# A change to a kernel

A Trainium2 kernel in Tile for eight cores. Each change is traced through the code before it is run; then its result is given, and at the end why.

## The inputs

From the reference program:

~~~python
kernel_name = 'mk_conv_preact_d2_conv_nchw512_2547f3'
~~~

The reference program's inputs, by name, type and shape, before any split over the cores:

~~~text
x: bfloat16 [4, 512, 64, 64]
L0_conv_norm_g: bfloat16 [512]
L0_conv_norm_b: bfloat16 [512]
L0_conv_in_proj_w: bfloat16 [512, 128]
L0_conv_conv_w: bfloat16 [256, 4]
L0_conv_conv_b: bfloat16 [256]
L0_conv_x_proj_w: bfloat16 [40, 256]
L0_conv_dt_proj_w: bfloat16 [256, 8]
L0_conv_dt_proj_b: bfloat16 [256]
L0_conv_A_log: bfloat16 [256, 16]
L0_conv_D_param: bfloat16 [256]
L0_conv_out_proj_w: bfloat16 [128, 256]
L0_conv_proj_w: bfloat16 [512, 512]
L0_conv_proj_b: bfloat16 [512]
L0_conv_skip_scale: bfloat16 [1]
L1_conv_w_qkv: bfloat16 [1536, 512]
L1_conv_b_qkv: bfloat16 [1536]
L1_conv_w_out: bfloat16 [512, 512]
L1_conv_b_out: bfloat16 [512]
~~~

## The kernel

This version passes the check below.

~~~python
import concourse.bass as bass
from concourse import mybir
F32 = mybir.dt.float32
BF = mybir.dt.bfloat16
A = mybir.AluOpType
AF = mybir.ActivationFunctionType
AX = mybir.AxisListType
GROUPS = [list(range(8))]
NB, L, BLK, NBLK, CH, NCH, CT, NS = 4, 4096, 1024, 4, 2048, 2, 256, 16
TT = BLK // 128
WAIT = 6
VMUL = (2, 6)
EXPSET = "natural_log_exp_and_others"
def input_shard_spec():
    return {}
def kernel(tc, ins, outs):
    with tc.manual_schedule(engines={mybir.EngineType.Activation, mybir.EngineType.DVE, mybir.EngineType.Pool, mybir.EngineType.SP}):
        _kernel(tc, ins, outs)
def _kernel(tc, ins, outs):
    nc = tc.nc
    from contextlib import ExitStack
    with ExitStack() as es:
        wp = es.enter_context(tc.tile_pool(name="wp", bufs=1))
        sp = es.enter_context(tc.tile_pool(name="sp", bufs=1))
        pp = es.enter_context(tc.psum_pool(name="pp", bufs=1))
        _body(tc, nc, ins, outs[0], wp, sp, pp)
def _body(tc, nc, ins, out, wp, sp, pp):
    v, s, g, t, sy = nc.vector, nc.scalar, nc.gpsimd, nc.tensor, nc.sync
    xv = ins["x"][:, :, :, :].rearrange("b c h w -> b c (h w)")
    ov = out[:, :, :, :].rearrange("b c h w -> b c (h w)")
    pid = sy.partition_id()
    hoff = (pid & 1) * 128
    ooff = 128 - hoff
    def W(shape, name, dt=BF):
        return wp.tile(shape, dt, name=name)
    def S(shape, name, bufs=1, dt=BF, tag=None):
        return sp.tile(shape, dt, name=name, tag=tag or name, bufs=bufs)
    wide = [True]
    turn = [0, 0]
    RING = ("m", "hp", "la", "m", "hp", "lb")
    def bank(tag, shape=(128, 512), dt=F32):
        if wide[0]:
            turn[0] += 1
            tag = RING[turn[0] % len(RING)]
        return pp.tile(list(shape), dt, name=tag, tag=tag, bufs=1 if tag[0] == "l" else 2)
    def M():
        return bank("m")
    def MB():
        return bank("m", (128, 8, 128), BF)
    def LM(lane):
        return bank("l" + lane)
    def LMB(lane):
        return bank("l" + lane, (128, 8, 128), BF)
    def evict(dst, src, func=AF.Copy, bias=None):
        turn[1] += 1
        if wide[0] and turn[1] % 2:
            if func == AF.Relu:
                v.tensor_scalar(dst, src, 0.0, None, A.max)
            elif func == AF.Identity:
                v.tensor_scalar(dst, src, bias, None, A.add)
            else:
                v.tensor_copy(dst, src)
        elif func == AF.Identity:
            s.activation(dst, src, func, bias=bias)
        else:
            s.activation(dst, src, func)
    def tok_load(b, tag="xt", bufs=2):
        xt = S([128, 4, NCH, CT], "xt", bufs, tag=tag)
        for k in range(NCH):
            src = xv[b].rearrange("(ck p) l -> p ck l", p=128)
            sy.dma_start(out=xt[:, :, k, :], in_=src[:, :, bass.ds(pid * CT + k * CH, CT)])
        return xt
    xts = {0: tok_load(0)}
    busy, silu_now = [False], [False]
    def exp_set():
        while silu_now[0]:
            yield
    def exchange(stream, full, pairs, **how):
        full = full if isinstance(full, list) else [full]
        if stream != "a":
            yield 2
        while busy[0]:
            yield
        busy[0] = True
        with tc.collective(replica_groups=GROUPS, shared_outs=full, sems=1, stream=stream) as cc:
            yield
            inc = 0
            for dst, src in pairs:
                inc += cc.remote_dma_broadcast_einops(dst, src, remote_sem=cc.sems[0], exact_deps=True, **how)
            cc.wait_inc(cc.sems[0], inc, acquire=full)
        if stream == "o":
            yield 2
        busy[0] = False
    GATHER = dict(repeat="R p f -> S p R f")
    SCATTER = dict(rearrange="R p S i -> S p R i")
    def moments(my, st6):
        mv = S([128, 4, 2], "mv", 1, F32)
        for ck in range(4):
            v.bn_aggr(mv[:, ck, :], st6[:, ck].rearrange("p a b -> p (a b)"))
        sq = S([128, 4], "sq4", 1, F32)
        v.tensor_tensor(sq[:], mv[:, :, 0], mv[:, :, 0], A.mult)
        v.tensor_copy(my[:, :, 0], mv[:, :, 0])
        v.tensor_tensor(my[:, :, 1], sq[:], mv[:, :, 1], A.add)
    def group_affine(my, m, nm, lane):
        sg = S([128, 8, m * 8], "sg" + nm, 1, F32)
        yield from exchange(lane, sg[:], [(sg[:], my[:].rearrange("p m a b -> p (m a b)"))], **GATHER)
        if nm == "y" and wide[0]:
            after(sg[0:1, 0, 0:8], 16)
            for _ in range(18):
                t.matmul(warm[0][:], idn[:], x1s[NB - 1][:, 0:2, 1, :], start=True, stop=True, skip_group_check=True)
        yield WAIT
        yield "F"
        ps = LM(lane)
        for r in range(8):
            t.matmul(ps[:, 0 : m * 8], gm[:], sg[:, r, :], start=r == 0, stop=r == 7)
        yield
        gs = S([128, m, 4, 2], "gs" + nm, 1, F32)
        v.tensor_copy(gs[:], ps[:, 0 : m * 8].rearrange("p (m a b) -> p m a b", m=m, b=2))
        ab = S([128, m, 2, 4], "ab" + nm, 2 if nm == "y" else 1, F32)
        var = S([128, m, 4], "var" + nm, 1, F32)
        v.tensor_tensor(var[:], gs[:, :, :, 0], gs[:, :, :, 0], A.mult)
        v.tensor_tensor(var[:], gs[:, :, :, 1], var[:], A.subtract)
        yield 1
        yield from exp_set()
        s.activation(var[:], var[:], AF.Ln, bias=eps5[:, 0:1])
        s.activation(ab[:, :, 0, :], var[:], AF.Exp, scale=-0.5)
        yield 4
        v.scalar_tensor_tensor(ab[:, :, 1, :], gs[:, :, :, 0], -1.0, ab[:, :, 0, :], A.mult, A.mult)
        return ab
    def tok_stats(my, xt3):
        st6 = S([128, 4, 1, 6], "st6", 1, F32)
        for ck in range(4):
            v.bn_stats(st6[:, ck, 0, :], xt3[:, ck, :])
        moments(my, st6)
    abx = {}
    def xstats():
        my = S([128, NB - 1, 4, 2], "my3", 1, F32)
        for b in range(1, NB):
            xt = tok_load(b, "a4", 1) if b > 1 else tok_load(b)
            xts.setdefault(b, xt) if b == 1 else None
            yield 2
            tok_stats(my[:, b - 1], xt[:].rearrange("p c k i -> p c (k i)"))
            yield
        ab = yield from group_affine(my, NB - 1, "x3", "a")
        for b in range(1, NB):
            abx[b] = ab[:, b - 1]
    xns, xncs = {}, {}
    def front(b):
        if b not in xts:
            xts[b] = tok_load(b)
            yield 2
        xt = xts[b]
        xt3 = xt[:].rearrange("p c k i -> p c (k i)")
        if b == 0:
            my = S([128, 1, 4, 2], "myx", 1, F32)
            tok_stats(my[:, 0], xt3)
            abx[0] = (yield from group_affine(my, 1, "x", "a"))[:, 0]
        ab = abx[b]
        xf = S([128, 4, 512], "xf", tag="a4")
        for ck in range(4):
            v.tensor_scalar(xf[:, ck, :], xt3[:, ck, :], ab[:, 0, ck : ck + 1], ab[:, 1, ck : ck + 1], A.mult, A.add)
        yield
        yield "F"
        pm = LM("a")
        for ck in range(4):
            t.matmul(pm[:], ones[:], xf[:, ck, :], start=ck == 0, stop=ck == 3)
        yield
        mb = S([128, 512], "mb")
        s.activation(mb[:], pm[:], AF.Copy)
        var = S([128, 512], "varx", 1, F32, tag="a2")
        s.activation(var[:], pm[:], AF.Square)
        xd = S([128, 4, 2, 512], "xd", 2)
        for ck in range(4):
            v.tensor_tensor(xd[:, ck, 1, :], xf[:, ck, :], xf[:, ck, :], A.mult)
        yield
        yield "F"
        pe = LM("a")
        for ck in range(4):
            t.matmul(pe[:], ones[:], xd[:, ck, 1, :], start=ck == 0, stop=ck == 3)
        v.tensor_tensor(xf[:], xf[:], mb[:].unsqueeze(1).broadcast_to([128, 4, 512]), A.subtract)
        yield
        v.tensor_tensor(var[:], pe[:], var[:], A.subtract)
        yield
        yield from exp_set()
        s.activation(var[:], var[:], AF.Ln, bias=eps5[:, 0:1])
        rs = S([128, 512], "rs", tag="mb")
        s.activation(rs[:], var[:], AF.Exp, scale=-0.5)
        yield 3
        v.tensor_tensor(xf[:], xf[:], rs[:].unsqueeze(1).broadcast_to([128, 4, 512]), A.mult)
        yield
        for ck in range(4):
            v.tensor_scalar(xd[:, ck, 0, :], xf[:, ck, :], ngf[:, ck : ck + 1], nbf[:, ck : ck + 1], A.mult, A.add)
        if b == 0:
            v.tensor_copy(xd[:, :, 1, :], xd[:, :, 0, :])
        else:
            yield
            s.activation(xd[:, :, 1, :], xd[:, :, 0, :], AF.Copy)
        xns[b] = xd
        yield
        xnc = S([128, 3 + L], "xnc", 2)
        v.memset(xnc[:, 0:3], 0.0)
        dst = xnc[:, 3 : 3 + L].rearrange("p (k r i) -> p k r i", k=NCH, r=8)
        src = xd[:].rearrange("p c d (k i) -> p k (c d) i", k=NCH)
        yield from exchange("a", xnc[:], [(dst[:, k], src[:, k]) for k in range(NCH)], **SCATTER)
        xncs[b] = xnc
        yield
    front0 = front(0)
    next(front0)
    def load(shape, name, src, dt=BF):
        tl = W(shape, name, dt)
        sy.dma_start(out=tl[:], in_=src)
        return tl
    def early_load(shape, name, tag, bufs, src):
        tl = S(shape, name, bufs, tag=tag)
        sy.dma_start(out=tl[:], in_=src)
        return tl
    inw = [
        early_load([128, 128], "inw0", "ht", 4, ins["L0_conv_in_proj_w"][bass.ds(hoff, 128), :]),
        early_load([128, 128], "inw1", "ht", 4, ins["L0_conv_in_proj_w"][bass.ds(ooff, 128), :]),
        early_load([128, 128], "inwz", "ht", 4, ins["L0_conv_in_proj_w"][bass.ds(hoff + 256, 128), :]),
    ]
    offs = [hoff, ooff]
    cw = [load([128, 4], f"cw{i}", ins["L0_conv_conv_w"][bass.ds(o, 128), :]) for i, o in enumerate(offs)]
    def col(name, key, off):
        return load([128, 1], name, ins[key][bass.ds(off, 128)].unsqueeze(1))
    cb = [col(f"cb{i}", "L0_conv_conv_b", o) for i, o in enumerate(offs)]
    xp = [early_load([40, 128], f"xp{i}", "ub", 8, ins["L0_conv_x_proj_w"][:, bass.ds(o, 128)]) for i, o in enumerate(offs)]
    dtw = load([128, 8], "dtw", ins["L0_conv_dt_proj_w"][bass.ds(hoff, 128), :])
    dtb = col("dtb", "L0_conv_dt_proj_b", hoff)
    alog = load([128, 16], "alog", ins["L0_conv_A_log"][bass.ds(hoff, 128), :])
    dpar = col("dpar", "L0_conv_D_param", hoff)
    def ch4(name, key):
        return load([128, 4], name, ins[key][:].rearrange("(k p) -> p k", p=128))
    ng = ch4("ng", "L0_conv_norm_g")
    nb = ch4("nb", "L0_conv_norm_b")
    pb = ch4("pb", "L0_conv_proj_b")
    bo = ch4("bo", "L1_conv_b_out")
    bv = load([128, 4], "bv", ins["L1_conv_b_qkv"][1024:1536].rearrange("(k p) -> p k", p=128))
    skb = load([128, 1], "skb", ins["L0_conv_skip_scale"][:].unsqueeze(0).broadcast_to([128, 1]))
    bqk = W([128, 1024], "bqk")
    g.memset(bqk[:], 0.0)
    sy.dma_start(out=bqk[0:1, :], in_=ins["L1_conv_b_qkv"][0:1024].unsqueeze(0))
    opw = early_load([128, 256], "opw", "jc", 1, ins["L0_conv_out_proj_w"][:, :])
    def load_rows(key, k0=0, n=4):
        src = ins[key][:, :].rearrange("(k p) c -> p k c", p=128)
        tl = S([128, n, 512], "stg", tag="jc")
        sy.dma_start(out=tl[:], in_=src[:, k0 : k0 + n, :])
        return tl
    s.preload_act_table_set(EXPSET)
    idn = W([128, 128], "idn")
    g.memset(idn[:], 1.0)
    g.affine_select(idn[:], idn[:], pattern=[[-1, 128]], compare_op=A.is_equal, fill=0.0, base=0, channel_multiplier=1)
    ones = W([128, 128], "ones")
    g.memset(ones[:], 1.0 / 512)
    e0 = W([128, 128], "e0")
    g.memset(e0[:], 0.0)
    g.memset(e0[0:1, :], 1.0)
    gm = W([128, 128], "gm", F32)
    g.memset(gm[:], 1.0 / 128)
    gmv = gm[:].rearrange("p (a b) -> p a b", b=16)
    g.affine_select(gmv, gmv, pattern=[[-16, 8], [0, 16]], compare_op=A.is_ge, fill=0.0, base=0, channel_multiplier=1)
    g.affine_select(gmv, gmv, pattern=[[16, 8], [0, 16]], compare_op=A.is_ge, fill=0.0, base=15, channel_multiplier=-1)
    eps5 = W([128, 1], "eps5", F32)
    g.memset(eps5[:], 1e-5)
    one1 = W([128, 1], "one1", F32)
    g.memset(one1[:], 1.0)
    mt = W([128, 4, 128], "mt")
    g.memset(mt[:], 0.0)
    def f32col(name, src, n=1):
        tl = W([128, n], name, F32)
        v.tensor_copy(tl[:], src[:])
        return tl
    cwf = [f32col(f"cwf{i}", cw[i], 4) for i in range(2)]
    cbf = [f32col(f"cbf{i}", cb[i]) for i in range(2)]
    dtbf = f32col("dtbf", dtb)
    ngf, nbf = f32col("ngf", ng, 4), f32col("nbf", nb, 4)
    bof, bvf = f32col("bof", bo, 4), f32col("bvf", bv, 4)
    an = W([128, 16], "an", F32)
    s.activation(an[:], alog[:], AF.Exp)
    v.tensor_scalar(an[:], an[:], -1.0, None, A.mult)
    ddiag = W([128, 128], "ddiag")
    v.tensor_scalar(ddiag[:], idn[:], dpar[:, 0:1], None, A.mult)
    sdiag = W([128, 128], "sdiag")
    v.tensor_scalar(sdiag[:], idn[:], skb[:, 0:1], None, A.mult)
    wx, wc, xpt = [], [], []
    for hf in range(2):
        ws = S([128, 4, 128], f"ws{hf}", tag="ja" if hf else "jb")
        for j in range(4):
            v.tensor_scalar(ws[:, j, :], inw[hf][:], cwf[hf][:, j : j + 1], None, A.mult)
        ps = MB()
        for j in range(4):
            t.transpose(ps[:, j, :], ws[:, j, :], idn[:])
        tl = W([128, 4, 128], f"wx{hf}")
        v.tensor_copy(tl[:], ps[:, 0:4, :])
        wx.append(tl)
    ps = MB()
    t.transpose(ps[:, 0, :], inw[2][:], idn[:])
    for hf in range(2):
        t.transpose(ps[:, 1 + hf, 0:40], xp[hf][:], idn[0:40, 0:40])
    t.transpose(ps[0:8, 3, :], dtw[:], idn[:])
    wz = W([128, 128], "wz")
    v.tensor_copy(wz[:], ps[:, 0, :])
    for hf in range(2):
        tl = W([128, 32], f"xpt{hf}")
        v.tensor_copy(tl[:], ps[:, 1 + hf, 8:40])
        xpt.append(tl)
    dtwt = W([8, 128], "dtwt")
    v.tensor_copy(dtwt[:], ps[0:8, 3, :])
    ps = M()
    for hf in range(2):
        t.matmul(ps[:, hf * 128 : hf * 128 + 128], xp[hf][0:8, :], dtwt[:], start=True, stop=True)
    for hf in range(2):
        tl = W([128, 128], f"wc{hf}")
        v.tensor_copy(tl[:], ps[:, hf * 128 : hf * 128 + 128])
        wc.append(tl)
    opt = W([128, 2, 128], "opt")
    prt = W([128, 4, 512], "prt")
    qkt = W([128, 4, 1536], "qkt")
    wot = W([128, 4, 512], "wot")
    pbias = W([128, 4], "pbias", F32)
    def weights_job():
        yield "F"
        ps = LMB("b")
        for h in range(2):
            t.transpose(ps[:, h, :], opw[:, h * 128 : h * 128 + 128], idn[:])
        yield
        s.activation(opt[:], ps[:, 0:2, :], AF.Copy)
        def flip(dst, src, r0, o0):
            yield "F"
            ps = LMB("b")
            for o in range(2):
                for ck in range(4):
                    t.transpose(ps[:, o * 4 + ck, :], src[:, r0 + o, ck * 128 : ck * 128 + 128], idn[:])
            yield
            s.activation(dst[:, :, o0 * 128 : o0 * 128 + 256].rearrange("p c (o f) -> p o c f", o=2), ps[:].rearrange("p (o c) f -> p o c f", o=2), AF.Copy)
        raw = S([128, 4, 512], "prraw", tag="ja")
        prw = load_rows("L0_conv_proj_w")
        for o2 in range(2):
            yield from flip(raw, prw, o2 * 2, o2 * 2)
        yield "F"
        psb = LM("b")
        for ot in range(4):
            for ck in range(4):
                t.matmul(psb[:, ot : ot + 1], raw[:, ck, ot * 128 : ot * 128 + 128], nb[:, ck : ck + 1], start=ck == 0, stop=ck == 3)
        yield 3
        v.tensor_tensor(pbias[:], psb[:, 0:4], pb[:], A.add)
        gt = S([128, 4, 512], "prg", tag="jb")
        for ck in range(4):
            v.tensor_scalar(gt[:, ck, :], raw[:, ck, :], ngf[:, ck : ck + 1], None, A.mult)
        yield
        yield "F"
        psw = LM("b")
        for ck in range(4):
            t.matmul(psw[:], ones[:], gt[:, ck, :], start=ck == 0, stop=ck == 3)
        yield
        for ck in range(4):
            v.tensor_tensor(prt[:, ck, :], gt[:, ck, :], psw[:], A.subtract)
        yield
        for o2 in range(6):
            if o2 % 2 == 0:
                qkw = load_rows("L1_conv_w_qkv", o2 * 2, 4)
            yield from flip(qkt, qkw, (o2 % 2) * 2, o2 * 2)
        wow = load_rows("L1_conv_w_out")
        wo2 = S([128, 4, 512], "wo2", tag="ja")
        for o in range(4):
            s.activation(wo2[:, o, :].rearrange("q (h d) -> q h d", h=8), wow[:, o, :].rearrange("q (d h) -> q h d", h=8), AF.Copy)
        yield
        for o2 in range(2):
            yield from flip(wot, wo2, o2 * 2, o2 * 2)
    preps, bds, ready = {}, {}, set()
    def prep(b, k):
        xnc = xncs[b]
        xc = [S([128, BLK], f"xc{i}", 2 - i) for i in range(2)]
        o = k * BLK
        def fill(lhs, rhs):
            out = []
            for q in range(2):
                ps = M()
                m = len(lhs)
                for j in range(m):
                    t.matmul(ps[:], lhs[j], rhs(j, q), start=j == 0, stop=j == m - 1)
                out.append(ps)
            return out
        def half(x, q):
            return x[:, q * 512 : q * 512 + 512]
        def conv(hf):
            return fill([wx[hf][:, j, :] for j in range(4)], lambda j, q: xnc[:, o + q * 512 + j : o + q * 512 + j + 512])
        def brows():
            out = []
            for q in range(2):
                pb_ = M()
                for hf in range(2):
                    t.matmul(pb_[0:16, :], xpt[hf][:, 0:16], half(xc[hf], q), start=hf == 0, stop=hf == 1)
                out.append(pb_)
            return out
        def bstore(ps):
            br = S([16, BLK], "br")
            for q in range(2):
                s.activation(half(br, q), ps[q][0:16, :], AF.Copy)
            bd = nc.dram_tensor(f"bd{b}_{k}", [16, BLK], BF)
            return lambda: (sy.dma_start(out=bd[:, :], in_=br[:]), bd)[1]
        early = (b, k) == (0, 0)
        yield "F"
        ps = conv(0)
        yield
        for q in range(2):
            s.activation(half(xc[0], q), ps[q][:], AF.Silu, bias=cbf[0][:, 0:1])
        yield "F"
        ps = conv(1)
        yield
        for q in range(2):
            s.activation(half(xc[1], q), ps[q][:], AF.Silu, bias=cbf[1][:, 0:1])
        if early:
            bds[b, k] = bstore(brows())()
        yield "F"
        ps = fill([wz[:]], lambda j, q: xnc[:, o + q * 512 + 3 : o + q * 512 + 515])
        yield
        zs = S([128, BLK], "zs", 2)
        for q in range(2):
            s.activation(half(zs, q), ps[q][:], AF.Silu)
        s.preload_act_table_set(EXPSET)
        if not early:
            yield "F"
            ps = brows()
            yield
            store = bstore(ps)
        yield "F"
        ps = fill([wc[0][:], wc[1][:]], lambda j, q: half(xc[j], q))
        yield
        if not early:
            bds[b, k] = store()
        dt = S([128, BLK], "dt", 2, F32)
        dtx = S([128, BLK], "dtx", 2)
        for q in range(2):
            s.activation(half(dt, q), ps[q][:], AF.Exp, bias=dtbf[:, 0:1])
        yield 3
        v.tensor_scalar(dt[:], dt[:], 1e13, None, A.min)
        yield 1
        s.activation(dt[:], dt[:], AF.Ln, bias=one1[:, 0:1])
        yield 3
        for q in range(2):
            v.scalar_tensor_tensor(half(dt, q), ps[q][:], dtbf[:, 0:1], half(dt, q), A.add, A.max)
            if early:
                v.tensor_tensor(half(dtx, q), half(dt, q), half(xc[0], q), A.mult)
        ct = S([128, NS, TT], "ct", 2)
        preps[b, k] = (xc[0], zs, dt, ct, dtx)
        yield "F"
        ps = M()
        for j in range(TT):
            for hf in range(2):
                t.matmul(ps[:, j * 16 : j * 16 + 16], xc[hf][:, j * 128 : j * 128 + 128], xpt[hf][:, 16:32], start=hf == 0, stop=hf == 1)
        yield
        s.activation(ct[:], ps[:, 0 : TT * 16].rearrange("p (j n) -> p n j", n=NS), AF.Copy)
        if not early:
            g.tensor_tensor(dtx[:], dt[:], xc[0][:], A.mult)
        ready.add((b, k))
        yield
    carry = [W([128, NS], f"carry{i}") for i in range(2)]
    hts, ubs, das, dgs, hs, ys, ygs = {}, {}, {}, {}, {}, {}, {}
    steps = [(b, k, n) for b in range(NB) for k in range(NBLK) for n in range(NS)]
    def do_exp(i):
        b, k, n = steps[i]
        da = S([128, BLK], "da", 7, F32)
        s.activation(da[:], preps[b, k][2][:], AF.Exp, scale=an[:, n : n + 1])
        das[i] = da
    def do_diag(i):
        b, k, n = steps[i]
        if n % 2:
            return
        ct = preps[b, k][3]
        dg = S([128, 2, TT, 128], "dg", 3)
        g.affine_select(
            dg[:].rearrange("p c j t -> p (c j) t"),
            ct[:, n : n + 2].rearrange("p c j -> p (c j)").unsqueeze(2).broadcast_to([128, 2 * TT, 128]),
            pattern=[[0, 2 * TT], [-1, 128]], compare_op=A.is_equal, fill=0.0, base=0, channel_multiplier=1)
        dgs[i], dgs[i + 1] = dg[:, 0], dg[:, 1]
    def do_bload(i):
        b, k, n = steps[i]
        ub = ubs[i] = S([128, BLK], "ub", 8)
        sy.dma_start(out=ub[:], in_=bds[b, k][n : n + 1, :].broadcast_to([128, BLK]))
    def do_bmul(i):
        b, k, n = steps[i]
        (v if n % 8 in VMUL else g).tensor_tensor(ubs[i][:], ubs[i][:], preps[b, k][4][:], A.mult)
    def do_scan(i):
        b, k, n = steps[i]
        da, u = das.pop(i), ubs.pop(i)
        cr = carry[(b * NBLK + k) % 2][:, n : n + 1]
        h = hs[i] = S([128, BLK], "h", 4)
        v.tensor_tensor_scan(h[:], da[:], u[:], cr if k > 0 else 0.0, A.mult, A.add)
    def do_carry(i):
        b, k, n = steps[i]
        h = hs.pop(i)
        if k < NBLK - 1:
            g.tensor_copy(carry[(b * NBLK + k + 1) % 2][:, n : n + 1], h[:, BLK - 1 : BLK])
    def do_tr(i):
        h = hs[i]
        hp = pp.tile([128, TT, 128], BF, name="hp", tag="hp", bufs=2)
        for j in range(TT):
            t.transpose(hp[:, j, :], h[:, j * 128 : j * 128 + 128], idn[:])
        ht = hts[i] = S([128, TT, 128], "ht", 4)
        s.activation(ht[:], hp[:], AF.Copy)
    def do_y(i):
        b, k, n = steps[i]
        xc, zs = preps[b, k][0], preps[b, k][1]
        if n == 0:
            ys[b, k] = [pp.tile([128, 512], F32, name="y", tag="y", bufs=2) for _ in range(2)]
            for q in range(2):
                t.matmul(ys[b, k][q][:], ddiag[:], xc[:, q * 512 : q * 512 + 512], start=True, stop=False, skip_group_check=True)
        y = ys[b, k]
        ht, dg = hts.pop(i), dgs.pop(i)
        for j in range(TT):
            t.matmul(y[j // 4][:, (j % 4) * 128 : (j % 4) * 128 + 128], ht[:, j, :], dg[:, j, :], start=False, stop=n == NS - 1, skip_group_check=True)
    def do_gate(b, k):
        y, zs = ys[b, k], preps[b, k][1]
        if k % 2 == 0:
            ygs[b, k // 2] = S([128, CH], "yg", 1)
        yg = ygs[b, k // 2]
        for q in range(2):
            o = (k % 2) * BLK + q * 512
            v.tensor_tensor(yg[:, o : o + 512], y[q][:], zs[:, q * 512 : q * 512 + 512], A.mult)
        if k % 2 == 1:
            lanea.add(post1(b, k // 2))
    x1s, st6s = {}, {}
    stores, step_now, warm = [], [0], []
    seen = {BF: nc.dram_tensor("seen", [2, 8], BF), F32: nc.dram_tensor("seenf", [2, 8], F32)}
    def after(src, m):
        sy.dma_start(out=seen[src.dtype][0:1, :], in_=src)
        for _ in range(min(m, len(stores))):
            _, fn, *args = stores.pop(0)
            fn(*args)
    def post1(b, k):
        ya = S([128, 8, CT], "ya", tag="a4")
        yield from exchange("a", ya[:], [(ya[:], ygs[b, k][:].rearrange("p (r i) -> p r i", r=8))], **SCATTER)
        if (b, k) == (NB - 1, NCH - 1):
            after(ya[0:1, 0, 0:8], 9)
        yield WAIT
        xd, xt = xns[b], xts[b]
        if k == 0:
            x1s[b] = S([128, 4, NCH, CT], "x1", 2)
            st6s[b] = S([128, 4, NCH, 6], "st6y", 2, F32)
        x1 = x1s[b]
        ym = S([128, 4, CT], "ym", tag="a2")
        for c2 in range(2):
            yield "F"
            ps = LM("a")
            for cc in range(2):
                c = c2 * 2 + cc
                o = ps[:, cc * CT : cc * CT + CT]
                for h in range(2):
                    t.matmul(o, opt[:, h, :], ya[:, c * 2 + h, :], start=h == 0, stop=False)
                t.matmul(o, sdiag[:], xd[:, c, 0, k * CT : k * CT + CT], start=False, stop=True)
            yield 1 + c2
            evict(ym[:, c2 * 2 : c2 * 2 + 2, :], ps[:].rearrange("p (a b) -> p a b", a=2))
        yield 3
        sq = S([128, 4, CT], "ysq", 1)
        v.tensor_tensor(sq[:], ym[:], ym[:], A.mult)
        yield
        yield "F"
        ps = LM("a")
        for z, src in enumerate((ym, sq)):
            for c in range(4):
                t.matmul(ps[:, z * CT : z * CT + CT], ones[:], src[:, c, :], start=c == 0, stop=c == 3)
        yield
        var = S([128, CT], "vary", 1, F32)
        s.activation(var[:], ps[:, 0:CT], AF.Square)
        yield 3
        v.tensor_tensor(var[:], ps[:, CT : 2 * CT], var[:], A.subtract)
        yield
        yield from exp_set()
        s.activation(var[:], var[:], AF.Ln, bias=eps5[:, 0:1])
        s.activation(var[:], var[:], AF.Exp, scale=-0.5)
        for o2 in range(2):
            yield "F"
            ps = LM("a")
            for oo in range(2):
                ot = o2 * 2 + oo
                for ck in range(4):
                    t.matmul(ps[:, oo * CT : oo * CT + CT], prt[:, ck, ot * 128 : ot * 128 + 128], ym[:, ck, :], start=ck == 0, stop=ck == 3)
            yield 3 - 2 * o2
            tm = S([128, 2, CT], "tm", 1, F32, tag="ysq")
            v.tensor_tensor(tm[:], ps[:].rearrange("p (a b) -> p a b", a=2), var[:].unsqueeze(1).broadcast_to([128, 2, CT]), A.mult)
            for oo in range(2):
                ot = o2 * 2 + oo
                v.scalar_tensor_tensor(x1[:, ot, k, :], tm[:, oo, :], pbias[:, ot : ot + 1], xt[:, ot, k, :], A.add, A.add)
                v.bn_stats(st6s[b][:, ot, k, :], x1[:, ot, k, :])
            yield
        if k == NCH - 1:
            laneb.add(post2(b))
            if b + 2 < NB:
                lanea.add(front(b + 2))
    def post2(b):
        x13 = x1s[b][:].rearrange("p c k i -> p c (k i)")
        my = S([128, 1, 4, 2], "myy", 1, F32)
        moments(my[:, 0], st6s[b])
        ab = (yield from group_affine(my, 1, "y", "b"))[:, 0]
        xg = S([128, 4, 512], "xg", tag="ja")
        for ck in range(4):
            v.tensor_scalar(xg[:, ck, :], x13[:, ck, :], ab[:, 0, ck : ck + 1], ab[:, 1, ck : ck + 1], A.mult, A.add)
        yield
        qk = S([128, 4, 1024], "qk", tag="jc")
        for tt in range(4):
            for hf in range(2):
                yield "F"
                ps = LM("b")
                for ck in range(4):
                    t.matmul(ps[:], xg[:, ck, tt * 128 : tt * 128 + 128], qkt[:, ck, hf * 512 : hf * 512 + 512], start=ck == 0, stop=False)
                t.matmul(ps[:], e0[:], bqk[:, hf * 512 : hf * 512 + 512], start=False, stop=True)
                yield
                evict(qk[:, tt, hf * 512 : hf * 512 + 512], ps[:], AF.Relu)
        yield "F"
        ps = LM("b")
        for p in range(4):
            for tt in range(4):
                t.matmul(ps[:, p * 128 : p * 128 + 128], qk[:, tt, p * 128 : p * 128 + 128], qk[:, tt, 512 + p * 128 : 512 + p * 128 + 128], start=tt == 0, stop=tt == 3)
        yield
        kq = S([128, 4, 64], "kq", 1)
        psv = ps[:].rearrange("p (a b) -> p a b", a=4)
        evict(kq[0:64], psv[0:64, :, 0:64])
        evict(kq[64:128], psv[64:128, :, 64:128])
        kg = S([128, 8, 256], "kg", tag="jc")
        yield from exchange("b", kg[:], [(kg[:], kq[:].rearrange("p a b -> p (a b)"))], **GATHER)
        vt = S([128, 4, 512], "vt", tag="jb")
        for p in range(4):
            yield "F"
            ps = LM("b")
            for ck in range(4):
                t.matmul(ps[:], qkt[:, ck, 1024 + p * 128 : 1024 + p * 128 + 128], xg[:, ck, :], start=ck == 0, stop=ck == 3)
            yield
            evict(vt[:, p, :], ps[:], AF.Identity, bvf[:, p : p + 1])
        yield WAIT - 4
        yield "F"
        ps = LM("b")
        for r in range(8):
            t.matmul(ps[:, 0:256], idn[:], kg[:, r, :], start=r == 0, stop=r == 7)
        yield 1
        psv = ps[:, 0:256].rearrange("p (a b) -> p a b", a=4)
        n4 = S([128, 4], "n4", 2, F32)
        v.reduce_sum(n4[:], psv, axis=AX.X)
        v.tensor_scalar(n4[:], n4[:], 1e-6, None, A.add)
        v.reciprocal(n4[:], n4[:])
        for hh in range(2):
            q = slice(hh * 64, hh * 64 + 64)
            v.tensor_tensor(mt[q, :, hh * 64 : hh * 64 + 64], psv[q], n4[q].unsqueeze(2).broadcast_to([64, 4, 64]), A.mult)
        yield
        gw = S([128, 4, 512], "gw", tag="jc")
        for p in range(4):
            yield "F"
            ps = LM("b")
            t.matmul(ps[:], mt[:, p, :], wot[:, p, :], start=True, stop=True)
            yield
            evict(gw[:, p, :], ps[:])
        fin = S([128, 4, 512], "fin", tag="ja")
        last = b == NB - 1
        m = 4 if last else 2
        def store(src, ot, k, h):
            dst = ov[b, ot * 128 + h * 64 : ot * 128 + h * 64 + 64, k * CH : (k + 1) * CH].rearrange("p (r i) -> p r i", r=8)
            sy.dma_start(out=dst, in_=src)
        for ot in range(4):
            yield "F"
            ps = LM("b")
            for p in range(4):
                t.matmul(ps[:], gw[:, p, ot * 128 : ot * 128 + 128], vt[:, p, :], start=p == 0, stop=False)
            t.matmul(ps[:], idn[:], x13[:, ot, :], start=False, stop=True)
            yield
            evict(fin[:, ot, :], ps[:], AF.Identity, bof[:, ot : ot + 1])
            if last:
                ob = [S([128, 8, CT], "ob", 7, tag="da") for _ in range(NCH)]
                yield from exchange(("o", "a", "b", "o")[ot], [x[:] for x in ob], [(ob[k][:], fin[:, ot, k * CT : k * CT + CT]) for k in range(NCH)], **GATHER)
                for k in range(NCH):
                    sy.dma_start(out=ov[b, ot * 128 : ot * 128 + 128, k * CH : (k + 1) * CH].rearrange("p (r i) -> p r i", r=8), in_=ob[k][:])
            elif ot % 2:
                ob = nc.dram_tensor(f"ob{b}_{ot}", [128, 8, 1024], BF)
                yield from exchange("o", ob[:, :, :], [(ob[:, :, :], fin[:, ot - 1 : ot + 1, :].rearrange("p a b -> p (a b)"))], **GATHER)
                obv = ob[:, :, :].rearrange("p r (o k i) -> p r o k i", o=2, k=NCH)
                for o in range(2):
                    for k in range(NCH):
                        for h in range(2):
                            stores.append((step_now[0] + WAIT, store, obv[h * 64 : h * 64 + 64, :, o, k, :], ot - 1 + o, k, h))
        yield
    class Lane:
        def __init__(self, pace):
            self.pace = pace
            self.gens, self.at, self.filling = [], 0, False
        def add(self, gen):
            self.gens.append(gen)
        def _run(self, step):
            while self.gens:
                try:
                    got = next(self.gens[0])
                except StopIteration:
                    self.gens.pop(0)
                    continue
                self.filling = got == "F"
                self.at = step if self.filling else step + (got * 2 if got else self.pace)
                return
        def advance(self, step):
            if step >= self.at and not self.filling:
                self._run(step)
        def fill(self, step):
            if self.filling:
                self.filling = False
                self._run(step)
    lanea, laneb, lanep = Lane(2), Lane(1), Lane(2)
    def drain(gen):
        for _ in gen:
            pass
    drain(front0)
    drain(prep(0, 0))
    laneb.add(weights_job())
    lanea.add(xstats())
    lanea.add(front(1))
    LA, LD, LB, LU, LC = 6, 1, 7, 4, 2
    N = len(steps)
    nexp = 0
    for i in range(LB):
        do_bload(i)
    nmul = 0
    while nmul < LU:
        do_bmul(nmul)
        nmul += 1
    while nexp < LA:
        do_exp(nexp)
        nexp += 1
    for i in range(LD):
        do_diag(i)
    wide[0] = False
    for i in range(N + 3):
        n = 15
        step_now[0] = i
        if i == N + 2:
            wide[0] = True
        if i < N:
            b, k, n = steps[i]
            if n == 0:
                if k < NBLK - 1:
                    lanep.add(prep(b, k + 1))
                elif b + 1 < NB:
                    lanep.add(prep(b + 1, 0))
        silu = n in (1, 2) and lanep.gens
        silu_now[0] = bool(silu)
        laneb.pace = 2 if i < (NB - 1) * NBLK * NS else 1
        lanea.advance(2 * i)
        laneb.advance(2 * i)
        laneb.fill(2 * i)
        if LC <= i < N + LC:
            do_carry(i - LC)
        if i < N:
            do_scan(i)
            if i >= 4 and steps[i - 4][2] == NS - 1:
                do_gate(*steps[i - 4][:2])
            lanep.advance(2 * i)
            if stores and stores[0][0] <= i and i % 2 and (i < N - 12 or len(stores) > 12):
                _, fn, *args = stores.pop(0)
                fn(*args)
            if i + LD < N:
                do_diag(i + LD)
            for _ in range(2):
                if nmul <= min(i + LU, N - 1) and steps[nmul][:2] in ready:
                    do_bmul(nmul)
                    nmul += 1
            if i + LB < N:
                do_bload(i + LB)
        if 0 < i <= N:
            do_tr(i - 1)
        if 1 < i <= N + 1:
            if steps[i - 2][2] != 0:
                if steps[i - 2][2] == 1:
                    do_y(i - 3)
                do_y(i - 2)
        if i == N + 2:
            do_gate(*steps[N - 1][:2])
        if not silu:
            for _ in range(2 if n >= 9 and i % 2 else 1):
                if nexp <= min(i + LA, N - 1) and steps[nexp][:2] in preps:
                    do_exp(nexp)
                    nexp += 1
        lanep.fill(2 * i)
        lanea.fill(2 * i)
        laneb.advance(2 * i + 1)
        laneb.fill(2 * i + 1)
    i = N + 100
    warm.append(pp.tile([128, 512], F32, name="y", tag="y", bufs=2))
    while lanea.gens or laneb.gens:
        i += 100
        for lane in (lanea, laneb):
            lane.advance(i)
            lane.fill(i)
~~~

## The check

Each version is built for the chip and then run in the instruction-level simulator with its race detector on. The run must end, and the outputs must be finite and agree with the reference within bounds. A version can fail by a data race, a semaphore race, a deadlock, NaN or inf, wrong values, a read of memory that it has not written, or a refusal by the build. The simulator fills memory that was never written with NaN and refuses most reads of bytes that still belong to an earlier tile. Tile gives a tile its slot at its first write; tiles of one tag take their slots in the order in which the code first writes them, while other ready work may be reordered; a deadlock over slots is found when the kernel is built.

## Change 1, to the kernel above

~~~diff
--- before.py
+++ after.py
@@ -83,7 +83,7 @@
             yield
         busy[0] = True
         with tc.collective(replica_groups=GROUPS, shared_outs=full, sems=1, stream=stream) as cc:
-            yield
+            yield 2 if stream == "a" else 1
             inc = 0
             for dst, src in pairs:
                 inc += cc.remote_dma_broadcast_einops(dst, src, remote_sem=cc.sems[0], exact_deps=True, **how)
@@ -145,7 +145,7 @@
         for b in range(1, NB):
             abx[b] = ab[:, b - 1]
     xns, xncs = {}, {}
-    def front(b):
+    def front(b, lane="a"):
         if b not in xts:
             xts[b] = tok_load(b)
             yield 2
@@ -156,25 +156,25 @@
             tok_stats(my[:, 0], xt3)
             abx[0] = (yield from group_affine(my, 1, "x", "a"))[:, 0]
         ab = abx[b]
-        xf = S([128, 4, 512], "xf", tag="a4")
+        xf = S([128, 4, 512], "xf", tag="a4" if lane == "a" else "ja")
         for ck in range(4):
             v.tensor_scalar(xf[:, ck, :], xt3[:, ck, :], ab[:, 0, ck : ck + 1], ab[:, 1, ck : ck + 1], A.mult, A.add)
         yield
         yield "F"
-        pm = LM("a")
+        pm = LM(lane)
         for ck in range(4):
             t.matmul(pm[:], ones[:], xf[:, ck, :], start=ck == 0, stop=ck == 3)
         yield
         mb = S([128, 512], "mb")
         s.activation(mb[:], pm[:], AF.Copy)
-        var = S([128, 512], "varx", 1, F32, tag="a2")
+        var = S([128, 512], "varx", 1, F32, tag="a2" if lane == "a" else "jb")
         s.activation(var[:], pm[:], AF.Square)
         xd = S([128, 4, 2, 512], "xd", 2)
         for ck in range(4):
             v.tensor_tensor(xd[:, ck, 1, :], xf[:, ck, :], xf[:, ck, :], A.mult)
         yield
         yield "F"
-        pe = LM("a")
+        pe = LM(lane)
         for ck in range(4):
             t.matmul(pe[:], ones[:], xd[:, ck, 1, :], start=ck == 0, stop=ck == 3)
         v.tensor_tensor(xf[:], xf[:], mb[:].unsqueeze(1).broadcast_to([128, 4, 512]), A.subtract)
@@ -585,9 +585,9 @@
                 v.bn_stats(st6s[b][:, ot, k, :], x1[:, ot, k, :])
             yield
         if k == NCH - 1:
+            if b + 2 < NB:
+                laneb.add(front(b + 2, "b"))
             laneb.add(post2(b))
-            if b + 2 < NB:
-                lanea.add(front(b + 2))
     def post2(b):
         x13 = x1s[b][:].rearrange("p c k i -> p c (k i)")
         my = S([128, 1, 4, 2], "myy", 1, F32)
@@ -737,8 +737,10 @@
                 elif b + 1 < NB:
                     lanep.add(prep(b + 1, 0))
         silu = n in (1, 2) and lanep.gens
-        silu_now[0] = bool(silu)
-        laneb.pace = 2 if i < (NB - 1) * NBLK * NS else 1
+        silu_now[0] = bool(lanep.gens and n in (1, 2, 3))
+        if i < N and n != 3:
+            lanep.advance(2 * i)
+        laneb.pace = 2 if i < (NB - 1) * NBLK * NS and len(laneb.gens) < 2 else 1
         lanea.advance(2 * i)
         laneb.advance(2 * i)
         laneb.fill(2 * i)
@@ -748,7 +750,8 @@
             do_scan(i)
             if i >= 4 and steps[i - 4][2] == NS - 1:
                 do_gate(*steps[i - 4][:2])
-            lanep.advance(2 * i)
+            if n == 3:
+                lanep.advance(2 * i)
             if stores and stores[0][0] <= i and i % 2 and (i < N - 12 or len(stores) > 12):
                 _, fn, *args = stores.pop(0)
                 fn(*args)
~~~

### Trace

1. The hunks, in order.
 - `exchange`: the bare `yield` inside the open `tc.collective` becomes 2 for stream "a" and 1 otherwise.
 - `front(b, lane="a")`: with lane "b", `xf` takes tag "ja" instead of "a4", `varx` takes "jb" instead of "a2", and `pm`/`pe` take PSUM tag "lb" instead of "la".
 - `post1` end: `front(b + 2, "b")` goes on laneb ahead of `post2(b)`; lanea no longer gets it.
 - Main loop: `silu_now` covers n = 1, 2, 3; `lanep.advance` runs early in the step except at n = 3; laneb's pace is 1 when two or more generators wait.

2. Sizes and operands. `xf` is 4·512·2 = 4096 B, equal to `xg`, `fin` and `raw` in "ja". `varx` is 512·4 = 2048 B, below `vt`'s 4096 in "jb". No tag grows. "lb" is one [128,512] fp32 bank, the same shape as "la". Engines and dtypes are unchanged, so no operand rule is newly met.

3. Does the exchange's longer yield let two collectives open together? Every call passes `while busy[0]: yield` and then `busy[0] = True`, with no yield between, and clears it after the body. Front on laneb uses stream "a" while post1 on lanea also does, but the flag serialises them. The order is fixed by the step counter, so all eight cores trace the same sequence. `front0` and the tail ignore the amount: `drain` discards it, and the tail moves by 100.

4. Can the single-slot tags "ja", "jb" and "lb" block? That needs a second tile written while an older one still has readers to be traced. All later users of "ja" and "jb", and in the main loop those of "lb", are on laneb, whose `_run` drives only `self.gens[0]`. `weights_job` takes about 18 steps. Front's `xf` and `varx` get their last accesses before its exchange, and `post2` writes `xg` only after front has ended. In the other direction, `fin` of post2(0) is last read by its final exchange, before front(3) starts. No overlap.

5. The sharpest question: is `xncs[b]` set before `xnc = xncs[b]` in prep? prep(2,0) first runs at i = 112 and prep(3,0) at i = 176, now ahead of the lanea/laneb advances. Lanea first: xstats starts at i = 0, its collective runs 9 to 11, then 17, 18, 19. At 19 n = 3, now held if a prep is queued, so Ln falls at 20 and the return at 24. front(1) then sets `xncs[1]` at about 37, before 48.

6. post1(0,0) runs 38 to 64. post1(0,1) is added by the gate at 67 and starts at 68; its marks are 70, 76, 77, 79, 82, 83, 84, 87, 88, 91, 92, 93, 94. At 94 it queues front(2) and post2(0).
 In laneb substeps front(2) has: load 188, `xf` 192, first fill 193, second fill 195, then `exp_set` at 197 (i = 98, n = 2). It is held until substep 200. Then 206, 207, 208, and the exchange at 209. post1(1,0) holds `busy` over 100 to 102 only. The broadcast is at 213, i = 106. So `xncs[2]` exists before 112.

7. front(3) queues behind post2(0), the tighter case. post2(0) starts at 107: exchange 109–110, fill 116, Exp 118 (n = 6), `xg` 122. Eight qk fills end at 131 and `kq` is at 132. The exchange starts at 134, when post1(1,1) has just released `busy` in the earlier lanea advance, and ends at 135. `vt` ends at 139, the sum fill is at 141, `gw` ends at 147. The two "o" exchanges run 151–154 and 158–161.
 post1(1,1), started at 132, ends at 158 and queues front(3) and post2(1). front(3) begins at substep 323, `xf` 327, fills 328 and 330, Ln at 332 (i = 166, n = 6), then 338, 339, 340, exchange 341. post1(2,0) held `busy` over 164–166 only. The broadcast is at 345, i = 172. That is before 176, with three whole steps to spare.

8. Rotating tags under the new order.
 - `xd`, `xt` (2 slots): front(b+2) reuses slot b; post1(b,1), the last reader, has ended when it is queued.
 - `xnc`: xnc(3) replaces xnc(1), last read by prep(1,3), whose z fill is at i = 98.
 - `x1`: post1(2,0) writes at or after 172; post2(0) last reads `x13` by 156. post1(3,0) writes at or after 236; post2(1) starts near 173, and even at pace 2 would have its last fill near 222.
 - `yg` (1 slot): post1(2,1) can broadcast near 198, the next `yg` write is at 211.
 - `mb`: fronts never overlap, as front(1) ended at 38.

9. Does the early `lanep.advance` disturb slots? `zs` has two slots. prep(k+1) writes it at n = 3, and `do_gate` of k−1, its last reader, is traced in that same step (i − 4 has n = 15). The exception for n = 3 keeps the advance after `do_gate`. `dt` is first written at n = 5, `ct` at n = 13; the readers of block k−1 are past by then. `bds` is set at n = 5, before `do_bload` needs it at n = 9. `do_exp` tests `preps` and `do_bmul` tests `ready`.

10. Activation tables: Silu calls fall at n = 1, 2, 3, and `exp_set` now holds Ln and Exp of the lanes through n = 3. At n = 3 the lanes run before `zs`' Silu, hence the wider window. The Trainium skill's ScalarE page says a function missing from the active set gives wrong results, but that the compiler back end puts a load before activations that need one. In any case `do_exp` at n = 3 follows `s.preload_act_table_set(EXPSET)`. For i ≥ N, n = 15 clears the hold, so the tail cannot spin.

11. PSUM: in the main loop lanea and laneb hold separate tags "la" and "lb". The Trainium skill's PSUM page warns of collisions per bank and quadrant between engines; `pm` and `pe` are ordinary tiles with tracked accesses, each a whole bank, and each group opens with `start=ck == 0`.

12. Weighing: no fault was found. The riskiest new access is prep(3,0)'s read of `xncs[3]`, now behind post2(0); `xncs[b] = xnc` at i = 172 closes it before i = 176. The remaining doubt is in the unseen collective code, with stream "a" shared by two lanes. The forecast is a pass.

Verdict before the run: it passes the check (chance of passing: 82 in 100).

### Result

The version deadlocked.

~~~text
concourse.bass_interp.DeadlockException: Deadlock detected!
Tile la_4947 (needed by I-4948, InstMatmult from kernel.py::578) is waiting for a slot of tag 'la' (without tag= or offset=, a tile's tag is its name) of pool 'pp' (bufs=1); all of that tag's slots are held by la_4767.
Tile y_5398 (needed by I-5400, InstMatmult from kernel.py::508) is waiting for a slot of tag 'y' (without tag= or offset=, a tile's tag is its name) of pool 'pp' (bufs=2); all of that tag's slots are held by y_4739, y_4740.
Tile vary_4830 (needed by I-4831, InstTensorTensor from kernel.py::121) is waiting for a slot of tag 'vary' (without tag= or offset=, a tile's tag is its name) of pool 'sp' (bufs=1); all of that tag's slots are held by vary_4779.
Tile m_5093 (needed by I-5094, InstMatmult from kernel.py::451) is waiting for a slot of tag 'm' (without tag= or offset=, a tile's tag is its name) of pool 'pp' (bufs=2); all of that tag's slots are held by m_4816, m_4819.
Tile ub_4866 (needed by I-4867, InstDMACopy from kernel.py::480) is waiting for a slot of tag 'ub' (without tag= or offset=, a tile's tag is its name) of pool 'sp' (bufs=8); all of that tag's slots are held by ub_4557, ub_4587, ub_4618, ub_4659, ub_4697, ub_4726, ub_4793, ub_4838.
Tile dg_4959 (needed by I-4960, InstTensorScalarAffineSelect from kernel.py::472) is waiting for a slot of tag 'dg' (without tag= or offset=, a tile's tag is its name) of pool 'sp' (bufs=3); all of that tag's slots are held by dg_4723, dg_4835, dg_4892.
If the tiles on a line above must be live at the same time, raise bufs= for their tag or give some of them another tag.
Core 0, ins I-4832, InstTensorTensor from kernel.py::122 deadlocked waiting for instruction I-4831, InstTensorTensor from kernel.py::121 to complete in instruction I-4832
Core 0, ins I-4834, InstTensorScalarPtr from kernel.py::489 deadlocked waiting for instruction I-4832, InstTensorTensor from kernel.py::122 to start in instruction I-4834
[cut]
~~~

## Trying a fix

The message says that `vary_4830`, needed by I-4831 at line 121, waits for the one slot of tag `vary`, held by `vary_4779`. Two tiles share that tag: `post1` names its [128, CT] `var` "vary", and `group_affine` builds `"var" + nm` with nm "y". Recounted, `post1(1,0)` writes its tile with Square at step 116 and reads it on DVE at 119, 123 and 125. Queuing `front(b + 2, "b")` before `post2(b)` moves `post2(0)` to 107, so its `var` is written on DVE at 117. DVE keeps trace order, so the releasing reads stand behind the blocked write; `la_4767`, likely the bank the 119 subtract reads, stays held too. A repair can separate the two tiles. Tag `varx`, used only by the drained `front(0)`'s `group_affine`, has the same size.

~~~diff
--- before.py
+++ after.py
@@ -118,5 +118,5 @@
         v.tensor_copy(gs[:], ps[:, 0 : m * 8].rearrange("p (m a b) -> p m a b", m=m, b=2))
         ab = S([128, m, 2, 4], "ab" + nm, 2 if nm == "y" else 1, F32)
-        var = S([128, m, 4], "var" + nm, 1, F32)
+        var = S([128, m, 4], "var" + nm, 1, F32, tag="varx" if nm == "y" else None)
         v.tensor_tensor(var[:], gs[:, :, :, 0], gs[:, :, :, 0], A.mult)
         v.tensor_tensor(var[:], gs[:, :, :, 1], var[:], A.subtract)
~~~

With separate tags the write at 117 needs no slot from lane a, so DVE reaches the subtract at 119 and the held bank is released. No SBUF is added: the 16-byte `varx` slot exists, and `post2` runs one at a time on laneb. The `varx` of `front` has its own tags, `a2` or `jb`. The remaining risk is a second fault in later steps that this early deadlock hid; the recount of `x1`, `yg`, `xd` and `xnc` finds none. Chance of passing: 85 in 100.

The patched version passed the check.

The run confirms that a slot apart from `post1`'s lets the traced order stand, and no second fault showed. It was not run on a chip. The patch cures the fault: it adds no order beyond reuse of a slot idle since `front(0)`, and gives up no part of the change. The equal size, which holds while m is 1 for "x" and "y", only keeps the slot from growing; a tag's slots take the size of its largest tile. The hunks of the change were not tested singly.

## Why change 1 failed

A tile takes its slot at its first write, and DVE, listed in `tc.manual_schedule`, keeps traced order. A write that waits for a slot therefore cannot stand before the DVE reads that would free it. `S` uses the name as the tag where no `tag=` is given, so such tiles of equal name share slots.

Before the change, lanea queued `front(b + 2)` ahead of `post1(b + 1, 0)`, while `post2(b)` went straight onto laneb. `group_affine` was done with its variance before `post1` wrote its own.

On a chip. The build stops while the instructions are being ordered, so no program exists and nothing reaches a chip.

The trace in hindsight. Steps 4 and 8 went wrong by selection. Step 4 asks only about "ja", "jb" and "lb", and step 8 lists other tags. Neither expands `"var" + nm` or lists `vary`, so step 4's "No overlap" holds only for the tags that it names.

The trace already held the deciding numbers. Step 6 gives post1(0,1) starting at 68 with marks at 84 and 87. Shifted by 32 for post1(1,0), which starts at 100, they become the write and the first DVE read. Step 7 puts post2(0)'s fill at 116, and its own write follows one step later, between the two.

Step 11 keeps "la" and "lb" apart, which is true in the main loop but leaves the shared SBUF tag unseen. Step 12's "no fault was found" therefore fails, and so does its choice of the read of `xncs[3]` as the riskiest access.

To carry over. When work moves between interleaved lanes, expand every computed tile name, list each tag that both lanes use, and compare each first write that needs a used slot with the last access of the tile that holds it, in the traced order of the in-order engines.
